# A change to a kernel

A Trainium2 kernel in raw Bass. Each change is traced through the code before it is run; then its result is given, and at the end why.

## The inputs

From the reference program:

~~~python
kernel_name = 'mk_gnn_resnorm_d2_gnn_r16_2f83c0'
~~~

The reference program's inputs, by name, type and shape:

~~~text
x: float32 [2500, 128]
src: int32 [82500]
dst: int32 [82500]
edge_attr_100: float32 [82500, 100]
edge_weight: float32 [82500]
L0_gnn_mlp_w1: float32 [6, 100, 128]
L0_gnn_mlp_b1: float32 [6, 128]
L0_gnn_mlp_w2: float32 [6, 128, 128]
L0_gnn_mlp_b2: float32 [6, 128]
L0_gnn_conv_w1: float32 [6, 128, 128]
L0_gnn_conv_w2: float32 [6, 128, 128]
L0_gnn_conv_b2: float32 [6, 128]
L0_gnn_lin_w: float32 [6, 128, 128]
L0_gnn_lin_b: float32 [6, 128]
L1_gnn_W1: float32 [3, 128, 128]
L1_gnn_b1: float32 [3, 128]
L1_gnn_W2: float32 [3, 128, 128]
L1_gnn_b2: float32 [3, 128]
L1_gnn_eps: float32 [3]
~~~

## The kernel

This version passes the check below. Parts that the changes do not touch are left out, as marked.

~~~python
import concourse.bass as bass
from concourse import mybir
from contextlib import ExitStack
import math
P = 128
N = 2500
E = 82500
F = 128
G = 100
L0 = 6
L1 = 3
TPG = 4
GE = TPG * P
M = 4
U = 24
J = U // M
NIT = 7
# ... lines 18 to 20 left out
NQ_GROUPS = NIT * J * (M - 1)
# ... lines 22 to 27 left out
assert J * (M - 1) % RS == 0
BG = -(-REAL // (L0 * NIT))
BT = BG * TPG
NG = BG * L0 * NIT
# ... lines 32 to 38 left out
WIN, PWIN = 32, 128
KMAX = N // WIN + 1
FILL_CHUNK, FILL_FIRST = 4, 14
CH = 512
NCH = -(-N // CH)
NP = NCH * CH
START_MAX = N
NCOL = N + WIN
AGG = N + PWIN
NB = NP // P
PAD = 2 * TPG
LEAD = M
# ... lines 51 to 56 stand in the diff
RANK_BLOCKS = 3
RANK_CHUNKS = [(b, min(b + RANK_BLOCKS, BLOCKS)) for b in range(0, BLOCKS, RANK_BLOCKS)]
CUTOFF = 10.0
LN2 = math.log(2.0)
XCLAMP = 40.0
# ... lines 62 to 66 left out
NW_CW2, NW_LIN, NW_NEXT, NW_CB2, NW_LB, NW_N = 0, F, 2 * F, 3 * F, 3 * F + 1, 3 * F + 2
# ... lines 68 to 76 left out
def gnn_program(nc, xT_d, srcc_d, dst_d, plan_d, ew_d, attr_d, rec_d, edge_w_d, b2_d, first_w_d, node_w_d, gin_w_d,
# ... lines 78 to 85 left out
    with ExitStack() as ctx:
# ... lines 87 to 90 left out
        def sem(name):
            return ctx.enter_context(nc.semaphore(name))
        def slot_sems(name, n=M):
            return [sem(f"{name}{i}") for i in range(n)]
        hT = sb("hT", [P, NP])
        aggT = sb("aggT", [P, AGG])
# ... lines 97 to 101 left out
        half_col = sb("half_col", [P, 1])
# ... lines 103 to 111 left out
        node_w = sb("node_w", [P, NW_N])
        cb2_ln2 = sb("cb2_ln2", [P, 1])
# ... lines 114 to 191 left out
        stage = rows[:, 0:NCH, :]
# ... lines 193 to 201 left out
        xc = sb("xc", [P, 2, GE])
# ... lines 203 to 206 left out
        hid = sb("hid", [P, 3, GE])
        lg = msg
# ... lines 209 to 214 left out
        ps_h, ps_w, (ps_a, ps_g) = (psum(name, 2) for name in ("ps_h", "ps_w", "ps_a"))
        ps_turn = [ps_a, ps_g]
        ps_rank = ps_h + ps_w + ps_turn
        ps_pair = ctx.enter_context(nc.psum_tensor("ps_pair", [P, 1024], f32))
        ps_t = [ps_pair[:, 0:512], ps_pair[:, 512:1024]]
# ... lines 220 to 232 left out
        edge_w_in, node_w_in, gin_w_in = sem("edge_w_in"), sem("node_w_in"), sem("gin_w_in")
# ... lines 234 to 242 left out
        mm2_done, msg_done, agg_done, add_done = (slot_sems(s) for s in
# ... lines 244 to 246 left out
        select_done, picked_done = sem("select_done"), sem("picked_done")
# ... lines 248 to 254 left out
            ("hi_done", "mid_done", "lo_done", "agg_sum", "agg_in"))
        proj_done, proj_copied = sem("proj_done"), sem("proj_copied")
        n_prod1, n_clamp, n_exp, n_act, n_ssp, n_prod2 = (sem(s) for s in
# ... lines 258 to 263 stand in the diff
        ln_dev, ln_sq, ln_var, ln_newton, ln_log, ln_inv, ln_done, ln_keep = (sem(s) for s in
            ("ln_dev", "ln_sq", "ln_var", "ln_newton", "ln_log", "ln_inv", "ln_done", "ln_keep"))
        out_done = sem("out_done")
# ... lines 267 to 270 left out
        table_rows = [t.rearrange("(c j p) f -> c p j f", j=CH // P, p=P) for t in table_d]
        def load_starts(engine, starts, first, most):
            return nc.values_load_multi_w_load_instructions(starts[0:1, bass.ds(first, TPG)], engines=(engine,),
# ... lines 274 to 292 left out
        class Uses:
# ... lines 294 to 304 left out
            def value(self, u):
                return self.reg(J, u // M + 1 + PRIME)
# ... lines 307 to 310 left out
            def wait_step(self, sem, u):
                self.eng.wait_ge(sem, self.reg(U, u + 1))
# ... lines 313 to 316 left out
            def wait_attr(self, u):
                self.eng.wait_ge(attr_in[u % AS], self.reg(J, u // M + 1, 16))
            def wait_select(self, u):
                self.eng.wait_ge(select_in[u // M % 2], self.reg(J // 2, u // M // 2 + 1, 16))
        def wait_rows(eng, done, it, u):
            use = use_of(u)
            last = (NIT - 1) * J * (M - 1)
            absent = [sum(TPG - gathers_of(last + a) for a in range(J * (M - 1)) if a % RS == use % RS and a <= b) * 16
                      for b in (J * (M - 1), use)]
            each = J * (M - 1) // RS * TPG * 16
# ... lines 327 to 330 left out
            eng.wait_ge(rows_in[use % RS], eng.snap(done * (NIT * each - absent[0]) + it * each + landed))
        def tiles_at(i):
            return [q for q in range(BT) if COUNT_STEP[q] == i]
        def nodes_in(c):
# ... lines 335 to 340 stand in the diff
            eng.wait_ge(counts_ready, 1)
            return eng.value_load(most_edges_i[0:1, 0:1], min_val=0, max_val=COUNT_MAX + 1)
        block = ctx.enter_context(nc.Block())
        @block.sync
        def _(sp):
# ... lines 346 to 350 left out
            sp.dma_start(hT[:, :], xT_d).then_inc(first_in, 16)
# ... lines 352 to 357 left out
            sp.dma_start(node_w[:, :], node_w_d[0]).then_inc(node_w_in, 16)
# ... lines 359 to 361 left out
            for c in range(CLEARS):
                sp.dma_start(zeros[:, c, :], aggT[:, 0:PT * REC // CLEARS]).then_inc(perm_clear, 16)
# ... lines 364 to 382 left out
            K = load_passes(sp)
            def node_rows(half, rows_stored, rows_used):
                sp.wait_ge(table_in, rows_stored)
                sp.wait_ge(mm2_done[(U - 1) % M], rows_used)
                sp.dma_start(table.rearrange("p (b f) -> p b f", f=F), table_blocks[half]).then_inc(node_rows_in, 16)
            def edge_loads(layer):
                half = sp.snap(layer & 1)
# ... lines 390 to 414 left out
            with sp.Fori(0, L0) as layer:
                edge_loads(layer)
                with sp.If(layer < L0 - 1):
                    sp.wait_ge(add_done[(U - 1) % M], (layer + 1) * (K * (NIT * J)) + PRIME)
                    edge_weights(layer + 1)
            sp.wait_ge(add_done[(U - 1) % M], L0 * (K * (NIT * J)) + PRIME)
            sp.dma_start(xT, xT_d).then_inc(x_in, 16)
            sp.wait_ge(node_w_in, 16 * (L0 + 1))
            sp.wait_ge(proj_done, (L0 + 1) * NCH)
# ... lines 424 to 428 left out
        def _(pool):
            pool.memset(half_pi[:, :], math.pi / 2).then_inc(consts_set, 1)
            pool.memset(half_col[:, :], 0.5).then_inc(consts_set, 1)
# ... lines 432 to 442 left out
            pool.sem_inc(gate, 1)
# ... lines 444 to 453 left out
            K = load_passes(pool)
            def gather(layer, half):
                pool.wait_ge(table_in, layer * (16 * NCH) + 16 * NCH)
                pool.sem_inc(gate, 1)
                with pool.Fori(0, K) as k:
                    for it in range(NIT):
                        uses = Uses(pool, layer * (K * NIT) + k * NIT + it)
                        for u in range(U):
# ... lines 462 to 466 left out
                            pool.sem_inc(gate, 1)
# ... lines 468 to 476 left out
            with pool.If(most > COUNT_MAX):
                each = load_each_passes(pool)
                with pool.Fori(0, L1) as g:
                    pool.wait_ge(table_in, g * (16 * NCH) + (L0 + 2) * (16 * NCH))
                    pool.sem_inc(gate, 1)
                    with pool.Fori(0, each) as k:
                        with pool.Fori(0, EACH) as t:
# ... lines 484 to 487 left out
                            pool.sem_inc(gate, 1)
# ... lines 489 to 492 left out
        def _(pe):
            for s in mm1_done + mm2_done + agg_done + [select_done]:
                pe.sem_inc(s, PRIME)
            for s in tile_counted:
                pe.sem_inc(s, 1)
            def project(d, c, m, copied):
                pe.wait_ge(proj_copied, copied)
                for j in range(CH // P):
                    mm = pe.matmul(ps_t[d % 2][:, j * P:(j + 1) * P], hT[:, c * CH + j * P:c * CH + (j + 1) * P],
                                   m, start=True, stop=True)
                mm.then_inc(proj_done, 1)
# ... lines 504 to 509 left out
            for i in range(2 * len(RANK_CHUNKS)):
                first, end = RANK_CHUNKS[i % len(RANK_CHUNKS)]
# ... lines 512 to 517 left out
            for g in range(NP_GROUPS):
# ... lines 519 to 525 left out
                for t in range(TPG):
                    mm = pe.matmul(ps_w[g % 2][:, t * P:(t + 1) * P], xc[:, g % 2, t * P:(t + 1) * P], ident,
                                   start=True, stop=True)
                mm.then_inc(perm_turned, 1)
            pe.wait_ge(perm_kept, NP_GROUPS)
            K = load_passes(pe)
            def select_rows(uses, it, u, layer):
# ... lines 533 to 536 left out
                uses.wait_permuted(picked_done, u - M)
                for t in range(TPG):
                    mm = pe.matmul(ps_g[:, t * F:(t + 1) * F], select[:, u // M % 2, t * P:(t + 1) * P],
                                   table[:, bass.ds(starts[t], F)], start=True, stop=True)
                mm.then_inc(select_done, 1)
            def second_product(uses, it, u, layer):
# ... lines 543 to 546 left out
                for t in range(TPG):
                    mm = pe.matmul(ps_w[u % 2][:, t * F:(t + 1) * F], hid[:, u % 2, t * P:(t + 1) * P],
                                   edge_w[:, EW_W2:EW_W2 + F], start=False, stop=(t == TPG - 1), skip_group_check=True)
                mm.then_inc(mm2_done[u % M], 1)
            def aggregate(uses, u):
# ... lines 552 to 554 left out
                uses.wait(add_done, u - 1)
                for t in range(TPG):
                    if permuted(u):
                        mm = pe.matmul(ps_a[:, t * PWIN:(t + 1) * PWIN], msg[:, u % 2, t * F:(t + 1) * F], phot[:, t, :],
                                       start=True, stop=True)
                    else:
                        mm = pe.matmul(ps_a[:, 0:WIN], msg[:, u % 2, t * F:(t + 1) * F], hot[:, (u % M - 1) * TPG + t, :],
                                       start=(t == 0), stop=(t == TPG - 1))
                mm.then_inc(agg_done[u % M], 1)
            def count_tile(uses, q):
# ... lines 565 to 568 left out
                for first in range(0, NB * WIN, 512):
                    end = min(first + 512, NB * WIN)
                    pe.matmul(ps_c[:, first:end], low_hot[:, q % 2, :], pair_hot[:, q % 2, first:end],
# ... lines 572 to 574 left out
            def chunk_prod1(start, done):
                pe.wait_ge(proj_copied, done + (NCH + 1))
                pe.matmul(ps_t[0], node_w[:, NW_CW2:NW_CW2 + F], aggT[:, bass.ds(start, CH)],
                          start=True, stop=True).then_inc(n_prod1, 1)
            def chunk_prod2(done):
                pe.wait_ge(n_ssp, done)
                pe.matmul(ps_t[1], node_w[:, NW_LIN:NW_LIN + F], step_one, start=True, stop=True
                          ).then_inc(n_prod2, 1)
            def chunk_project(done):
                pe.wait_ge(h_done, done)
                for j in range(CH // P):
                    mm = pe.matmul(ps_t[0][:, j * P:(j + 1) * P], step_one[:, j * P:(j + 1) * P],
                                   node_w[:, NW_NEXT:NW_NEXT + F], start=True, stop=True)
                mm.then_inc(proj_done, 1)
            def prime(layer):
                pe.wait_ge(edge_w_in, layer * 32 + 32)
                pe.wait_ge(b1_set, layer + 1)
                pe.wait_ge(h_kept, layer * NCH + 1)
                for j in range(2):
                    for t in range(TPG):
                        mm = pe.matmul(ps_w[j][:, t * F:(t + 1) * F], ones_row[:, :], b2_row[:, :], start=(t == 0),
                                       stop=(t == TPG - 1), skip_group_check=True)
                mm.then_inc(primed, 1)
# ... lines 598 to 626 stand in the diff
                with pe.Fori(0, K) as k:
                    with pe.Fori(0, NIT) as it:
                        uses = Uses(pe, layer * (K * NIT) + k * NIT + it).ready(-1, -5)
                        early_step = load_early(pe, it)
                        for i in range(U):
                            uses.wait_attr(i)
                            uses.wait(ssp_done, i - 2)
                            pe.matmul(ps_h[i % 2][:, :], edge_w[0:G1, EW_W1:EW_W1 + F], attr[:, i % AS, :],
                                      start=True, stop=True).then_inc(mm1_done[i % M], 1)
                            if i >= 2:
                                second_product(uses, it, i - 2, layer)
                            else:
                                with pe.If(it > 0):
                                    second_product(uses, it, i - 2, layer)
                                if i == 1:
                                    with pe.If(k * NIT + it < 1):
                                        keep_turning(FILL_FIRST)
                            if i == 3:
                                with pe.If(early_step > 0):
                                    chunk_project(layer * NCH + load_early(pe, it, 1))
                            for q in tiles_at(i - 1):
                                count_tile(uses, q)
                            if i >= 4:
                                aggregate(uses, i - 4)
                            else:
                                with pe.If(it > 0):
                                    aggregate(uses, i - 4)
                            if i == 0:
                                with pe.If(early_step > 0):
                                    early = load_early(pe, it, 1)
                                    pe.wait_ge(node_w_in, layer * 16 + 16)
                                    uses.wait(add_done, -1 - ADD_LAG)
                                    uses.wait_count(count_added, -1)
# ... lines 660 to 675 stand in the diff
                    pe.wait_ge(ln_done, r * NCH + c + 1 - len(ps_dev))
                pe.matmul(ps_dev[c % len(ps_dev)], centring, col(hT, c), start=True, stop=False)
                pe.matmul(ps_dev[c % len(ps_dev)], centring, col(xT, c), start=False, stop=True).then_inc(ln_dev, 1)
            def variance(r, c):
                pe.wait_ge(ln_sq, r * NCH + c + 1)
                if r:
                    pe.wait_ge(h_done, (r * L1 + L0) * NCH)
                if c >= 2:
                    pe.wait_ge(ln_done, r * NCH + c - 1)
                pe.matmul(ps_w[c % 2][:, :], mean_mat[:, :], lg[:, c % 2, :], start=True, stop=True).then_inc(ln_var, 1)
            def sum_counts(c):
                if c >= 2:
                    pe.wait_ge(total_seen, c - 1)
                pe.matmul(ps_turn[c % 2][:, 0:nodes_in(c)], ones_mat[:, :], counts[:, NB, c * CH:c * CH + nodes_in(c)],
# ... lines 690 to 702 left out
            pe.wait_ge(x_in, 16)
            pe.wait_ge(centring_set, 1)
            pe.wait_ge(proj_copied, (L0 + 1) * NCH + 2)
            layer_norm(0)
# ... lines 707 to 717 stand in the diff
                          start=True, stop=True).then_inc(n_prod2, 1)
            def turn(g, c):
                if c >= 2 or not isinstance(g, int):
                    pe.wait_ge(staged, g * NCH + c - 1)
                for j in range(CH // P):
                    mm = pe.matmul(ps_turn[c % 2][:, j * P:(j + 1) * P], hT[:, c * CH + j * P:c * CH + (j + 1) * P],
                                   ident[:, :], start=True, stop=True)
                mm.then_inc(turned, 1)
            def sums(g, c, r, blocks):
                for b in blocks:
                    first, last = (r, b) == (0, 0), (r, b) == (2, NB - 1)
                    if c == 0 and b % (CH // P) == 0:
                        pe.wait_ge((hi_done, mid_done, lo_done)[r], g * NCH + b // (CH // P) + 1)
                    if first:
                        pe.wait_ge(agg_in, g * NCH + c + 1)
                    mm = pe.matmul(ps_t[c % 2][:, 0:nodes_in(c)], parts[r][:, b * P:(b + 1) * P],
                                   counts[:, b, c * CH:c * CH + nodes_in(c)], start=first, stop=last)
                    if last:
                        mm.then_inc(agg_sum, 1)
            most = load_most_edges(pe)
            with pe.If(most > COUNT_MAX):
                each = load_each_passes(pe)
                with pe.Fori(0, L1) as g:
                    for c in range(NCH):
                        pe.wait_ge(ln_done, NCH)
                        pe.wait_ge(h_done, g * NCH + L0 * NCH)
                        project(c, c, ident[:, :], g * NCH + (L0 + 1) * NCH + c + 1)
                    with pe.Fori(0, each) as k:
                        with pe.Fori(0, EACH) as t:
                            n = pe.snap(g * (each * EACH) + k * EACH + t)
# ... lines 748 to 757 left out
            with pe.Else():
# ... lines 759 to 762 left out
                with pe.Fori(0, L1) as g:
                    early, late = range(0, NB - CH // P), range(NB - CH // P, NB)
                    sums(g, 0, 0, early)
                    pe.wait_ge(h_done, (g + L0) * NCH)
# ... lines 767 to 771 left out
                    for c in range(1, NCH + 1):
# ... lines 773 to 780 left out
                        if c < NCH:
                            sums(g, c, 2, range(NB // 2))
                            pe.wait_ge(h_done, (g + L0) * NCH + c)
# ... lines 784 to 787 left out
            for c in range(NCH):
# ... lines 789 to 791 left out
                for j in range(CH // P):
                    mm = pe.matmul(ps_turn[c % 2][:, j * P:(j + 1) * P], hT[:, c * CH + j * P:c * CH + (j + 1) * P],
                                   ident[:, :], start=True, stop=True)
                mm.then_inc(out_prod, 1)
        @block.scalar
        def _(act):
            act.preload_act_table_set("natural_log_exp_and_others")
            act.sem_inc(proj_copied, 2)
            for s in log_done + seeded + [picked_done]:
                act.sem_inc(s, PRIME)
            def store(rows_of_chunk, c, copies, half):
                def to(table):
                    act.wait_ge(proj_copied, copies + 2)
                    act.dma_start(table_rows[table][bass.ds(c, 1)].rearrange("c p j f -> (c p) j f"),
                                  rows_of_chunk.rearrange("p (j f) -> p j f", f=F)).then_inc(table_in, 16)
                if isinstance(half, int):
                    to(half)
                else:
                    with act.If(half > 0):
                        to(1)
                    with act.Else():
                        to(0)
            def project(table, d, c, half):
                act.wait_ge(proj_done, table * NCH + d + 1)
                act.copy(stage[:, c, :], ps_t[d % 2]).then_inc(proj_copied, 1)
# ... lines 817 to 821 left out
            act.activation(cut[:, :], cut[:, :], ACT.Sin, bias=half_pi[:, :], scale=-math.pi / CUTOFF
                           ).then_inc(cosine_done, 1)
            act.preload_act_table_set("natural_log_exp_and_others")
            for g in range(NP_GROUPS):
# ... lines 826 to 828 left out
                act.copy(ex[0:REC, g % 2, :], ps_h[g % 2][0:REC, :])
                act.copy(msg[:, g % 2, :], ps_w[g % 2][:, :]).then_inc(perm_kept, 1)
            K = load_passes(act)
            def chunk_softplus(done):
                act.wait_ge(n_clamp, done)
                act.activation(step_one, step_one, ACT.Exp).then_inc(n_exp, 1)
                act.wait_ge(n_exp, done)
                act.activation(step_one, step_one, ACT.Ln, bias=half_col[:, :], scale=0.5).then_inc(n_act, 1)
            def chunk_store(c, done, half):
                act.wait_ge(proj_done, done + NCH)
                act.wait_ge(table_in, (done + (NCH - 1)) * 16)
                act.copy(stage_one, ps_t[0]).then_inc(proj_copied, 1)
                store(stage_one, c, done + NCH, half)
            def keep_picked(uses, v):
                uses.wait_permuted(select_done, v)
                uses.wait(msg_done, v - M)
                act.copy(picked, ps_g[:, :]).then_inc(picked_done, 1)
            def seed(uses, v):
# ... lines 847 to 862 stand in the diff
                act.wait_ge(primed, layer + 1)
                act.copy(seed_rows[:, :], ps_w[0][:, 0:F]).then_inc(seed_kept, 1)
                act.wait_ge(seed_kept, layer + 1)
                with act.Fori(0, K) as k:
                    with act.Fori(0, NIT) as it:
                        uses = Uses(act, layer * (K * NIT) + k * NIT + it)
                        uses.ready(-1, -5)
                        early_step = load_early(act, it)
# ... lines 871 to 877 stand in the diff
                                    chunk_store(act.snap(early - 1), layer * NCH + early, next_half)
                            uses.wait(mm1_done, u)
                            act.activation(xc[:, u % 2, :], ps_h[u % 2][:, :], ACT.Exp).then_inc(exp_done, 1)
                            uses.wait_step(exp_done, u)
                            act.activation(xc[:, u % 2, :], xc[:, u % 2, :], ACT.Ln, bias=half_col[:, :]
# ... lines 883 to 886 left out
                                seed(uses, u - 1)
                            else:
                                with act.If(it > 0):
# ... lines 890 to 899 stand in the diff
                              ).then_inc(node_w_in, 16)
            act.wait_ge(table_in, (L0 + 1) * NCH * 16)
            def layer_norm(r):
                for c in range(NCH + 3):
                    if c < NCH:
# ... lines 905 to 907 left out
                        act.activation(lg[:, c % 2, :], ps_dev[c % len(ps_dev)], ACT.Square).then_inc(ln_sq, 1)
                    if 1 <= c <= NCH:
# ... lines 910 to 913 left out
                        act.activation(ex[:, d % 2, :], ps_w[d % 2][:, :], ACT.Ln, bias=eps_col[:, :]
                                       ).then_inc(ln_log, 1)
                        act.wait_ge(ln_log, r * NCH + d + 1)
                        act.activation(ex[:, d % 2, :], ex[:, d % 2, :], ACT.Exp, scale=-0.5).then_inc(ln_inv, 1)
                    if c >= 3 and r == 0:
                        act.wait_ge(ln_done, c - 2)
# ... lines 920 to 928 stand in the diff
                act.wait_ge(turned, g * NCH + c + 1)
                if not isinstance(g, int):
                    act.wait_ge(lo_done, g * NCH + c + 1 - NCH)
                act.copy(stage[:, c, :], ps_turn[c % 2][:, :]).then_inc(staged, 1)
            act.sem_inc(agg_in, 2)
            act.sem_inc(agg_sum, 1)
            most = load_most_edges(act)
            with act.If(most > COUNT_MAX):
                with act.Fori(0, L1) as g:
                    for c in range(NCH):
                        project(g + (L0 + 1), c, c, 0)
                    act.sem_inc(agg_in, NCH)
# ... lines 941 to 943 left out
            with act.Else():
                for c in range(NCH - 1):
                    keep_turned(0, c)
                with act.Fori(0, L1) as g:
                    for c in range(NCH + 1):
                        if c == NCH - 1:
                            act.wait_ge(turned, g * NCH + NCH)
                            act.copy(stage[:, c, :], ps_turn[c % 2][:, :]).then_inc(staged, 1)
                        if c < NCH:
                            act.wait_ge(agg_sum, g * NCH + 1)
                            act.wait_ge(staged, g * NCH + c + 1)
                            act.copy(col(hi, c), stage[:, c, :]).then_inc(hi_done, 1)
                        if c >= 1:
                            act.wait_ge(rest_done, g * NCH + c)
                            act.copy(col(mid, c - 1), stage[:, c - 1, :]).then_inc(mid_done, 1)
# ... lines 959 to 971 left out
            for c in range(NCH):
                act.wait_ge(out_prod, c + 1)
                act.copy(stage[:, c, :], ps_turn[c % 2][:, :]).then_inc(out_copied, 1)
                act.wait_ge(out_copied, c + 1)
                full = min((N - c * CH) // P, CH // P)
                act.dma_start(out_d[c * CH:c * CH + full * P, :].rearrange("(j p) f -> p j f", p=P),
                              stage[:, c, 0:full * F].rearrange("p (j f) -> p j f", f=F)).then_inc(out_done, 16)
# ... lines 979 to 984 left out
        def _(dve):
            for s in ssp_done + msg_done + add_done + part_added + [hot_equal, hot_done]:
                dve.sem_inc(s, PRIME)
            for s in tile_hot + [count_added]:
                dve.sem_inc(s, 1)
            dve.sem_inc(each_add, 1)
            dve.sem_inc(gin_w_free, 1)
            dve.sem_inc(h_kept, 1)
            dve.memset(aggT[:, :], 0.0).then_inc(agg_clear, 1)
# ... lines 994 to 1056 left out
            for c, (first, end) in enumerate(RANK_CHUNKS):
                i = c + len(RANK_CHUNKS)
                dve.wait_ge(rank_sum, i + 1)
                dve.tensor_tensor(running[:, first * RT:end * RT], running[:, first * RT:end * RT],
                                  ps_rank[i % len(ps_rank)][:, 0:(end - first) * RT], ALU.subtract).then_inc(rank_used, 1)
# ... lines 1062 to 1156 left out
            dve.sem_inc(ready, 1)
            dve.wait_ge(counts_clear, CLEAR_PARTS)
            K = load_passes(dve)
# ... lines 1160 to 1162 left out
            def match(u):
                if permuted(u):
                    first = u % U // M * TPG
# ... lines 1166 to 1175 left out
            def add_window(uses, u, it):
                if permuted(u):
                    starts = load_starts(mybir.EngineType.DVE, pbase_i, it * (J * TPG) + (u // M * TPG + PAD), START_MAX)
                    uses.wait(agg_done, u)
                    uses.wait(add_done, u - 1)
                    for t in range(TPG):
# ... lines 1182 to 1184 left out
                        dve.tensor_tensor(window, window, ps_a[:, t * PWIN:(t + 1) * PWIN], ALU.add
                                          ).then_inc(part_added[t] if t < TPG - 1 else add_done[u % M], 1)
                else:
# ... lines 1188 to 1190 left out
                    uses.wait(add_done, u - 1)
                    dve.tensor_tensor(window, window, ps_a[:, 0:WIN], ALU.add).then_inc(add_done[u % M], 1)
            def message(uses, turn, it, u):
                match(u)
                uses.wait(mm2_done, u)
                if permuted(u):
                    uses.wait_permuted(picked_done, u)
# ... lines 1198 to 1201 left out
                dve.tensor_tensor(msg[:, u % 2, :], ps_w[u % 2][:, :], gathered, ALU.mult).then_inc(msg_done[u % M], 1)
# ... lines 1203 to 1251 left out
            def iteration_slices(it, n):
                first, pfirst = it * ((U - J) * TPG), it * (J * TPG)
                dve.tensor_copy(rel_now[:, :], rel[:, bass.ds(first, (U - J) * TPG)]).then_inc(slices_set, 1)
                dve.tensor_copy(cut_now[:, :], cut[:, bass.ds(first, (U - J) * TPG)]).then_inc(slices_set, 1)
                dve.tensor_copy(prel_now[:, :], prel[:, bass.ds(pfirst, J * TPG)]).then_inc(slices_set, 1)
                dve.tensor_copy(pcut_now[:, :], pcut[:, bass.ds(pfirst, J * TPG)]).then_inc(slices_set, 1)
                dve.wait_ge(slices_set, n * 4 + 4)
            def chunk_clamp(done):
                dve.wait_ge(n_prod1, done)
                dve.tensor_scalar(step_one, ps_t[0], node_w[:, NW_CB2:NW_CB2 + 1], XCLAMP, ALU.add, ALU.min
                                  ).then_inc(n_clamp, 1)
            def chunk_ssp(done):
# ... lines 1264 to 1271 stand in the diff
                                             in1=hT[:, bass.ds(start, CH)], op0=ALU.add, op1=ALU.add
                                             ).then_inc(signal, 1)
# ... lines 1274 to 1297 stand in the diff
                                  ).then_inc(cb2_set, 1)
                clear_shift(layer)
                with dve.Fori(0, K) as k:
# ... lines 1301 to 1303 left out
                    window_starts(layer * K + k)
                    with dve.Fori(0, NIT) as it:
                        n = dve.snap(layer * (K * NIT) + k * NIT + it)
                        uses = Uses(dve, n)
                        uses.ready(-1, -5)
                        turn = layer * K + k
                        counted = dve.snap(layer * NIT + it)
                        early_step = load_early(dve, it)
                        for i in range(U):
                            if i >= 5:
                                add_window(uses, i - 5, it)
                            else:
                                with dve.If(it > 0):
# ... lines 1317 to 1322 left out
                            uses.wait(mm2_done, i - 2)
                            dve.scalar_tensor_tensor(out=hid[:, i % 2, :], in0=xc[:, i % 2, :], scalar=LOG_MAX,
                                                     in1=ps_h[i % 2][:, :], op0=ALU.min, op1=ALU.max
# ... lines 1326 to 1339 stand in the diff
                                count_slices_now(counted, n)
                            for q in tiles_at(i):
                                count_hot(uses, q, n)
                            for q in tiles_at(i - 2):
                                if q % TPG == TPG - 1:
                                    add_counts(uses, q // TPG, counted)
                    uses = Uses(dve, layer * (K * NIT) + k * NIT + (NIT - 1))
                    for i in range(U, U + 5):
# ... lines 1348 to 1357 stand in the diff
            def layer_norm(r):
                for d in range(NCH):
                    dve.wait_ge(ln_inv, r * NCH + d + 1)
                    y, v, step = ex[:, d % 2, :], ps_w[d % 2][:, :], xc[:, d % 2, :]
# ... lines 1362 to 1370 left out
                    dve.tensor_tensor(col(hT, d), ps_dev[d % len(ps_dev)], step, ALU.mult).then_inc(ln_done, 1)
            dve.tensor_tensor(centring, ident, mean_mat[:, :], ALU.subtract).then_inc(centring_set, 1)
            for c in range(NCH):
                dve.wait_ge(total_summed, c + 1)
                dve.tensor_reduce(most_edges[:, c:c + 1], ps_turn[c % 2][:, 0:nodes_in(c)], AX.X, ALU.max
# ... lines 1376 to 1383 left out
                dve.wait_ge(gin_w_in, g * 16 + 16)
                dve.tensor_scalar(eps1[:, :], gin_w[:, GW_EPS:GW_EPS + 1], 1.0, None, ALU.add).then_inc(eps1_set, 1)
            def gin_z(g, c):
# ... lines 1387 to 1397 stand in the diff
            with dve.If(most > COUNT_MAX):
                each = load_each_passes(dve)
                with dve.Fori(0, L1) as g:
                    set_eps1(g)
                    dve.memset(aggT[:, :], 0.0).then_inc(agg_clear, 1)
                    clear_shift(g + L0)
                    with dve.Fori(0, each) as k:
                        dve.wait_ge(eps1_set, g + 1)
                        dve.wait_ge(agg_clear, g + (L0 + 1))
                        dve.wait_ge(shift_set, g + (L0 + 1))
                        window_starts(L0 * K + g * each + k)
                        with dve.Fori(0, EACH) as t:
                            n = dve.snap(g * (each * EACH) + k * EACH + t)
                            start = dve.value_load(base_i[0:1, bass.ds((t >> 2) + LEAD, 1)], min_val=0, max_val=START_MAX)
                            window_ready(L0 * K + g * each + k)
# ... lines 1413 to 1417 left out
                            window = aggT[:, bass.ds(start, WIN)]
# ... lines 1419 to 1425 left out
                    dve.wait_ge(h_done, (g + L0 + 1) * NCH)
                    dve.sem_inc(gin_w_free, 1)
            with dve.Else():
                with dve.Fori(0, L1) as g:
# ... lines 1430 to 1442 left out
                    dve.wait_ge(h_done, (g + L0 + 1) * NCH)
                    dve.sem_inc(gin_w_free, 1)
            layer_norm(1)
def kernel(x, src, dst, edge_attr_100, edge_weight, L0_gnn_mlp_w1, L0_gnn_mlp_b1, L0_gnn_mlp_w2, L0_gnn_mlp_b2,
# ... lines 1447 to 1467 left out
    for c, it in enumerate(EARLY_AT):
# ... lines 1469 to 1480 left out
    node_w = np.concatenate([arr(L0_gnn_conv_w2), arr(L0_gnn_lin_w), next_w, arr(L0_gnn_conv_b2)[:, :, None],
                             arr(L0_gnn_lin_b)[:, :, None]], axis=2)
    node_w = np.concatenate([node_w, node_w[:1]])
# ... lines 1484 to 1498 left out
~~~

## The check

Each version is built for the chip and then run in the instruction-level simulator with its race detector on. The run must end, and the outputs must be finite and agree with the reference within bounds. A version can fail by a data race, a semaphore race, a deadlock, NaN or inf, wrong values, a read of memory that it has not written, or a refusal by the build. The simulator fills memory that was never written with NaN and refuses most reads of bytes that still belong to an earlier tile. The race detector takes semaphore waits and drains, with what follows from them, as order. Queue order serves between TensorE's matmuls and transposes, except in the row-tile case below; on another engine it does not order a compute instruction's write after an earlier compute instruction's read, whatever the distance. It also counts as data races, when nothing orders them, two engines on one PSUM bank and 32-partition quadrant, reads included; two matmuls from different row tiles of one tiling mode into one bank and quadrant; and two Pool instructions in which different Q7 cores both read or both write the same 16 partitions, the cores being counted from each operand's start partition. A wait on an engine's compute instruction covers its earlier compute instructions. Most reads of SBUF or PSUM bytes last written under another tensor's name are refused, padding included.

## Change 1, to the kernel above

~~~diff
--- before.py
+++ after.py
@@ -51,6 +51,9 @@
 PRIME = 2
 EARLY_AT = [3, 5, 6]
 EARLY = len(EARLY_AT)
+HALF = CH // 2
+NLATE = 2 * (NCH - EARLY)
+STEPS = EARLY + NLATE
 ADD_LAG = 6
 COUNT_MAX = 255
 LOW = P
@@ -258,6 +261,7 @@
             ("n_prod1", "n_clamp", "n_exp", "n_act", "n_ssp", "n_prod2"))
         turned, staged, rest_done = sem("turned"), sem("staged"), sem("rest_done")
         out_prod, out_copied = sem("out_prod"), sem("out_copied")
+        half_h, half_proj, half_copied = sem("half_h"), sem("half_proj"), sem("half_copied")
         x_in, h_kept = sem("x_in"), sem("h_kept")
         h_done, agg_clear, z_done = sem("h_done"), sem("agg_clear"), sem("z_done")
         centring_set = sem("centring_set")
@@ -335,6 +339,12 @@
             return min(CH, N - c * CH)
         def col(t, c):
             return t[:, c * CH:(c + 1) * CH]
+        def half_of(t, i):
+            return t[:, i % 2, i // 2 * HALF:(i // 2 + 1) * HALF]
+        def bank_half(banks, i):
+            return banks[i % 2][:, i // 2 * HALF:(i // 2 + 1) * HALF]
+        def late_col(t, i):
+            return t[:, EARLY * CH + i * HALF:EARLY * CH + (i + 1) * HALF]
         def load_early(eng, it, least=0):
             return eng.value_load(early_now[0:1, bass.ds(it, 1)], min_val=least, max_val=EARLY)
         def load_most_edges(eng):
@@ -598,29 +608,47 @@
             def keep_turning(n):
                 for i in range(n):
                     pe.matmul(ps_g[:, 0:GE], ones_mat[:, :], still[:, :].broadcast_to([P, GE]), start=True, stop=True)
-            def late_chunks(layer, first):
-                pe.wait_ge(picked_done, (layer + 1) * (K * (NIT * J)) + PRIME)
-                pe.wait_ge(node_w_in, layer * 16 + 16)
-                pe.wait_ge(add_done[(U - 1) % M], (layer + 1) * (K * (NIT * J)) + PRIME)
-                for c in range(first, NCH + 2):
-                    if c < NCH:
-                        if c >= first + 2:
-                            pe.wait_ge(n_ssp, layer * NCH + c - 1)
+            def chunks_behind_edges(layer):
+                for c in range(EARLY + 2):
+                    if c < EARLY:
+                        if c >= 2:
+                            pe.wait_ge(n_ssp, layer * STEPS + c - 1)
                         pe.matmul(ps_h[c % 2][:, :], node_w[:, NW_CW2:NW_CW2 + F], col(aggT, c),
                                   start=True, stop=True).then_inc(n_prod1, 1)
-                        if c == NCH - 1:
-                            keep_turning(FILL_CHUNK)
                     d = c - 1
-                    if first <= d < NCH:
-                        pe.wait_ge(n_ssp, layer * NCH + d + 1)
-                        if d >= first + 2:
+                    if 0 <= d < EARLY:
+                        pe.wait_ge(n_ssp, layer * STEPS + d + 1)
+                        if d >= 2:
                             pe.wait_ge(h_done, layer * NCH + d - 1)
                         pe.matmul(ps_w[d % 2][:, :], node_w[:, NW_LIN:NW_LIN + F], hid[:, d % 2, :],
                                   start=True, stop=True).then_inc(n_prod2, 1)
                     d = c - 2
-                    if d >= first:
+                    if d >= 0:
                         pe.wait_ge(h_done, layer * NCH + d + 1)
                         project(d, d, node_w[:, NW_NEXT:NW_NEXT + F], layer * NCH + NCH + d + 1)
+            def project_half(layer, i):
+                c, half = EARLY + i // 2, i % 2
+                pe.wait_ge(half_h, layer * NLATE + i + 1)
+                if half == 0:
+                    pe.wait_ge(proj_copied, layer * NCH + NCH + c + 1)
+                for j in range(half * 2, half * 2 + 2):
+                    mm = pe.matmul(ps_t[c % 2][:, j * P:(j + 1) * P], hT[:, c * CH + j * P:c * CH + (j + 1) * P],
+                                   node_w[:, NW_NEXT:NW_NEXT + F], start=True, stop=True)
+                mm.then_inc(proj_done if half else half_proj, 1)
+            def late_halves(layer):
+                pe.wait_ge(n_ssp, layer * STEPS + EARLY)
+                pe.wait_ge(h_done, layer * NCH + EARLY)
+                for i in range(NLATE + 2):
+                    if i < NLATE:
+                        pe.matmul(bank_half(ps_h, i), node_w[:, NW_CW2:NW_CW2 + F], late_col(aggT, i),
+                                  start=True, stop=True).then_inc(n_prod1, 1)
+                    d = i - 1
+                    if 0 <= d < NLATE:
+                        pe.wait_ge(n_ssp, layer * STEPS + EARLY + d + 1)
+                        pe.matmul(bank_half(ps_w, d), node_w[:, NW_LIN:NW_LIN + F], half_of(hid, d),
+                                  start=True, stop=True).then_inc(n_prod2, 1)
+                    if i >= 2:
+                        project_half(layer, i - 2)
             pe.wait_ge(early_set, 1)
             with pe.Fori(0, L0) as layer:
                 prime(layer)
@@ -660,16 +688,18 @@
                                     chunk_prod1(pe.snap(early * CH - CH), layer * NCH + early)
                             if i == 2:
                                 with pe.If(early_step > 0):
-                                    chunk_prod2(layer * NCH + load_early(pe, it, 1))
+                                    chunk_prod2(layer * STEPS + load_early(pe, it, 1))
                     uses = Uses(pe, layer * (K * NIT) + k * NIT + (NIT - 1))
                     for i in range(U, U + 4):
                         if i - 2 < U:
                             second_product(uses, NIT - 1, i - 2, layer)
                         aggregate(uses, i - 4)
-                with pe.If(load_early(pe, NIT - 1) > 0):
-                    late_chunks(layer, EARLY)
-                with pe.Else():
-                    late_chunks(layer, 0)
+                pe.wait_ge(picked_done, (layer + 1) * (K * (NIT * J)) + PRIME)
+                pe.wait_ge(node_w_in, layer * 16 + 16)
+                pe.wait_ge(add_done[(U - 1) % M], (layer + 1) * (K * (NIT * J)) + PRIME)
+                with pe.If(load_early(pe, NIT - 1) < 1):
+                    chunks_behind_edges(layer)
+                late_halves(layer)
             def centre(r, c):
                 pe.wait_ge(h_done, (r * L1 + L0) * NCH - (NCH - 1 - c) * r)
                 if c >= len(ps_dev):
@@ -707,11 +737,11 @@
             def gin_prod1(g, c):
                 pe.wait_ge(z_done, g * NCH + c + 1)
                 if c >= 2:
-                    pe.wait_ge(n_act, (g + L0) * NCH + c - 1)
+                    pe.wait_ge(n_act, g * NCH + L0 * STEPS + c - 1)
                 pe.matmul(ps_h[c % 2][:, :], gin_w[:, GW_W1:GW_W1 + F], xc[:, c % 2, :],
                           start=True, stop=True).then_inc(n_prod1, 1)
             def gin_prod2(g, c):
-                pe.wait_ge(n_act, (g + L0) * NCH + c + 1)
+                pe.wait_ge(n_act, g * NCH + L0 * STEPS + c + 1)
                 if c >= 2:
                     pe.wait_ge(h_done, (g + L0) * NCH + c - 1)
                 pe.matmul(ps_w[c % 2][:, :], gin_w[:, GW_W2:GW_W2 + F], hid[:, c % 2, :],
@@ -847,16 +877,36 @@
                 uses.wait(msg_done, v - 2)
                 act.copy(ps_w[v % 2][:, :].rearrange("p (t f) -> p t f", f=F),
                          seed_rows[:, :].unsqueeze(1).broadcast_to([P, TPG, F])).then_inc(seeded[v % M], 1)
-            def late_chunks(layer, first, next_half):
-                for c in range(first, NCH + 2):
-                    if c < NCH:
-                        act.wait_ge(n_clamp, layer * NCH + c + 1)
+            def chunks_behind_edges(layer, next_half):
+                for c in range(EARLY + 2):
+                    if c < EARLY:
+                        act.wait_ge(n_clamp, layer * STEPS + c + 1)
                         act.activation(xc[:, c % 2, :], xc[:, c % 2, :], ACT.Exp).then_inc(n_exp, 1)
-                        act.wait_ge(n_exp, layer * NCH + c + 1)
+                        act.wait_ge(n_exp, layer * STEPS + c + 1)
                         act.activation(lg[:, c % 2, :], xc[:, c % 2, :], ACT.Ln, bias=half_col[:, :], scale=0.5
                                        ).then_inc(n_act, 1)
-                    if c >= first + 2:
+                    if c >= 2:
                         project(layer + 1, c - 2, c - 2, next_half)
+            def keep_half(layer, i, next_half):
+                c = EARLY + i // 2
+                if i % 2 == 0:
+                    act.wait_ge(half_proj, layer * (NLATE // 2) + i // 2 + 1)
+                    act.copy(stage[:, c, 0:HALF], ps_t[c % 2][:, 0:HALF]).then_inc(half_copied, 1)
+                else:
+                    act.wait_ge(proj_done, layer * NCH + NCH + c + 1)
+                    act.copy(stage[:, c, HALF:CH], ps_t[c % 2][:, HALF:CH]).then_inc(proj_copied, 1)
+                    act.wait_ge(half_copied, layer * (NLATE // 2) + i // 2 + 1)
+                    store(stage[:, c, :], c, layer * NCH + NCH + c + 1, next_half)
+            def late_halves(layer, next_half):
+                for i in range(NLATE + 2):
+                    if i < NLATE:
+                        act.wait_ge(n_clamp, layer * STEPS + EARLY + i + 1)
+                        act.activation(half_of(xc, i), half_of(xc, i), ACT.Exp).then_inc(n_exp, 1)
+                        act.wait_ge(n_exp, layer * STEPS + EARLY + i + 1)
+                        act.activation(half_of(lg, i), half_of(xc, i), ACT.Ln, bias=half_col[:, :], scale=0.5
+                                       ).then_inc(n_act, 1)
+                    if i >= 2:
+                        keep_half(layer, i - 2, next_half)
             act.wait_ge(early_set, 1)
             with act.Fori(0, L0) as layer:
                 next_half = act.snap((layer + 1) & 1)
@@ -871,7 +921,7 @@
                         for u in range(U):
                             if u == 1:
                                 with act.If(early_step > 0):
-                                    chunk_softplus(layer * NCH + load_early(act, it, 1))
+                                    chunk_softplus(layer * STEPS + load_early(act, it, 1))
                             if u == 3:
                                 with act.If(early_step > 0):
                                     early = load_early(act, it, 1)
@@ -890,10 +940,9 @@
                                     seed(uses, u - 1)
                     uses = Uses(act, layer * (K * NIT) + k * NIT + (NIT - 1))
                     seed(uses, U - 1)
-                with act.If(load_early(act, NIT - 1) > 0):
-                    late_chunks(layer, EARLY, next_half)
-                with act.Else():
-                    late_chunks(layer, 0, next_half)
+                with act.If(load_early(act, NIT - 1) < 1):
+                    chunks_behind_edges(layer, next_half)
+                late_halves(layer, next_half)
                 act.wait_ge(proj_done, layer * NCH + 2 * NCH)
                 act.wait_ge(h_kept, layer * NCH + NCH + 1)
                 act.dma_start(node_w[:, :], node_w_d[bass.ds(layer + 1, 1)].rearrange("a p t -> (a p) t")
@@ -920,9 +969,9 @@
                         act.copy(col(xT, c - 3), col(hT, c - 3)).then_inc(ln_keep, 1)
             layer_norm(0)
             def gin_relu(g, c):
-                act.wait_ge(n_prod1, (g + L0) * NCH + c + 1)
+                act.wait_ge(n_prod1, g * NCH + L0 * STEPS + c + 1)
                 if c >= 2:
-                    act.wait_ge(n_prod2, (g + L0) * NCH + c - 1)
+                    act.wait_ge(n_prod2, g * NCH + L0 * STEPS + c - 1)
                 act.activation(hid[:, c % 2, :], ps_h[c % 2][:, :], ACT.Relu,
                                bias=gin_w[:, GW_B1:GW_B1 + 1]).then_inc(n_act, 1)
             def keep_turned(g, c):
@@ -1264,8 +1313,8 @@
                 dve.wait_ge(n_act, done)
                 dve.scalar_tensor_tensor(out=step_one, in0=ps_t[0], scalar=cb2_ln2[:, :],
                                          in1=step_one, op0=ALU.add, op1=ALU.max).then_inc(n_ssp, 1)
-            def chunk_h(start, done):
-                dve.wait_ge(n_prod2, done)
+            def chunk_h(start, done, second):
+                dve.wait_ge(n_prod2, second)
                 dve.wait_ge(h_kept, done)
                 for out, signal in ((step_one, h_done), (hT[:, bass.ds(start, CH)], h_kept)):
                     dve.scalar_tensor_tensor(out=out, in0=ps_t[1], scalar=node_w[:, NW_LB:NW_LB + 1],
@@ -1274,24 +1323,44 @@
             def after_edges(layer):
                 with dve.If(layer < L0 - 1):
                     prepare_edge_weights(layer + 1)
-            def late_chunks(layer, first):
-                for c in range(first, NCH + 2):
-                    if c < NCH:
-                        dve.wait_ge(n_prod1, layer * NCH + c + 1)
+            def chunks_behind_edges(layer):
+                for c in range(EARLY + 2):
+                    if c < EARLY:
+                        dve.wait_ge(n_prod1, layer * STEPS + c + 1)
                         dve.tensor_scalar(xc[:, c % 2, :], ps_h[c % 2][:, :], node_w[:, NW_CB2:NW_CB2 + 1],
                                           XCLAMP, ALU.add, ALU.min).then_inc(n_clamp, 1)
-                    if first + 1 <= c <= NCH:
+                    if 1 <= c <= EARLY:
                         d = c - 1
-                        dve.wait_ge(n_act, layer * NCH + d + 1)
+                        dve.wait_ge(n_act, layer * STEPS + d + 1)
                         dve.scalar_tensor_tensor(out=hid[:, d % 2, :], in0=ps_h[d % 2][:, :], scalar=cb2_ln2[:, :],
                                                  in1=lg[:, d % 2, :], op0=ALU.add, op1=ALU.max).then_inc(n_ssp, 1)
-                    if c >= first + 2:
+                    if c >= 2:
                         d = c - 2
                         h = col(hT, d)
-                        dve.wait_ge(n_prod2, layer * NCH + d + 1)
+                        dve.wait_ge(n_prod2, layer * STEPS + d + 1)
                         dve.scalar_tensor_tensor(out=h, in0=ps_w[d % 2][:, :], scalar=node_w[:, NW_LB:NW_LB + 1], in1=h,
                                                  op0=ALU.add, op1=ALU.add).then_inc(h_done, 1)
-                dve.sem_inc(h_kept, NCH - first)
+                dve.sem_inc(h_kept, EARLY)
+            def late_halves(layer):
+                for i in range(NLATE + 2):
+                    if i < NLATE:
+                        dve.wait_ge(n_prod1, layer * STEPS + EARLY + i + 1)
+                        dve.tensor_scalar(half_of(xc, i), bank_half(ps_h, i), node_w[:, NW_CB2:NW_CB2 + 1],
+                                          XCLAMP, ALU.add, ALU.min).then_inc(n_clamp, 1)
+                    if 1 <= i <= NLATE:
+                        d = i - 1
+                        dve.wait_ge(n_act, layer * STEPS + EARLY + d + 1)
+                        dve.scalar_tensor_tensor(out=half_of(hid, d), in0=bank_half(ps_h, d), scalar=cb2_ln2[:, :],
+                                                 in1=half_of(lg, d), op0=ALU.add, op1=ALU.max).then_inc(n_ssp, 1)
+                    if i >= 2:
+                        d = i - 2
+                        h = late_col(hT, d)
+                        dve.wait_ge(n_prod2, layer * STEPS + EARLY + d + 1)
+                        dve.scalar_tensor_tensor(out=h, in0=bank_half(ps_w, d), scalar=node_w[:, NW_LB:NW_LB + 1], in1=h,
+                                                 op0=ALU.add, op1=ALU.add).then_inc(half_h, 1)
+                dve.wait_ge(half_h, layer * NLATE + NLATE)
+                dve.sem_inc(h_done, NCH - EARLY)
+                dve.sem_inc(h_kept, NCH - EARLY)
             with dve.Fori(0, L0) as layer:
                 dve.wait_ge(node_w_in, layer * 16 + 16)
                 dve.tensor_scalar(cb2_ln2[:, :], node_w[:, NW_CB2:NW_CB2 + 1], -LN2, None, ALU.add
@@ -1326,14 +1395,14 @@
                                                      ).then_inc(ssp_done[i % M], 1)
                             if i == 0:
                                 with dve.If(early_step > 0):
-                                    chunk_clamp(layer * NCH + load_early(dve, it, 1))
+                                    chunk_clamp(layer * STEPS + load_early(dve, it, 1))
                             if i == 1:
                                 with dve.If(early_step > 0):
-                                    chunk_ssp(layer * NCH + load_early(dve, it, 1))
+                                    chunk_ssp(layer * STEPS + load_early(dve, it, 1))
                             if i == 2:
                                 with dve.If(early_step > 0):
                                     early = load_early(dve, it, 1)
-                                    chunk_h(dve.snap(early * CH - CH), layer * NCH + early)
+                                    chunk_h(dve.snap(early * CH - CH), layer * NCH + early, layer * STEPS + early)
                                 window_ready(layer * K + k)
                                 uses.wait(msg_done, -1)
                                 iteration_slices(it, n)
@@ -1348,10 +1417,9 @@
                         add_window(uses, i - 5, NIT - 1)
                         if i - 3 < U:
                             message(uses, layer * K + k, NIT - 1, i - 3)
-                with dve.If(load_early(dve, NIT - 1) > 0):
-                    late_chunks(layer, EARLY)
-                with dve.Else():
-                    late_chunks(layer, 0)
+                with dve.If(load_early(dve, NIT - 1) < 1):
+                    chunks_behind_edges(layer)
+                late_halves(layer)
                 after_edges(layer)
                 with dve.If(layer < L0 - 1):
                     dve.memset(aggT[:, :], 0.0).then_inc(agg_clear, 1)
@@ -1387,11 +1455,11 @@
                 dve.wait_ge(eps1_set, g + 1)
                 dve.wait_ge(agg_in, g * NCH + c + 3)
                 if c >= 2:
-                    dve.wait_ge(n_prod1, (g + L0) * NCH + c - 1)
+                    dve.wait_ge(n_prod1, g * NCH + L0 * STEPS + c - 1)
                 dve.scalar_tensor_tensor(out=xc[:, c % 2, :], in0=col(hT, c), scalar=eps1[:, :],
                                          in1=col(aggT, c), op0=ALU.mult, op1=ALU.add).then_inc(z_done, 1)
             def gin_h(g, c):
-                dve.wait_ge(n_prod2, (g + L0) * NCH + c + 1)
+                dve.wait_ge(n_prod2, g * NCH + L0 * STEPS + c + 1)
                 dve.tensor_scalar(col(hT, c), ps_w[c % 2][:, :], gin_w[:, GW_B2:GW_B2 + 1], None, ALU.add
                                   ).then_inc(h_done, 1)
             most = load_most_edges(dve)
~~~

### Trace

1. The diff, in order.
 - Constants: NCH = 5, CH = 512, so `HALF` = 256, `NLATE` = 4, `STEPS` = 7.
 - New semaphores `half_h`, `half_proj`, `half_copied`.
 - New views `half_of`, `bank_half`, `late_col`.
 - TensorE: `chunks_behind_edges` (chunks 0 to 2), `project_half`, `late_halves`; banks `ps_h`, `ps_w`, `ps_t`; bases `layer * STEPS`.
 - TensorE edge loop: `chunk_prod2` rebased; the three waits at the layer's end hoisted out of the branch.
 - TensorE GIN waits on `n_act` rebased to `L0 * STEPS`.
 - ScalarE: `chunks_behind_edges`, `keep_half`, `late_halves`, rebased `chunk_softplus` and `gin_relu`.
 - VectorE: `chunk_h` takes `second`; the two late functions; `chunk_clamp`, `chunk_ssp` and the GIN waits rebased.

2. Are the counts consistent? Per layer `n_prod1`, `n_clamp`, `n_exp`, `n_act`, `n_ssp` and `n_prod2` each rise by 3 (early steps or the fallback) plus 4 halves, 7 = `STEPS`. After six layers the value is 42 = `L0 * STEPS`, and GIN adds 5 per g, as `g * NCH + L0 * STEPS` says. `h_done` rises by 3 and then by `sem_inc(h_done, NCH - EARLY)` = 2, so 5. `h_kept` rises by 3 and 2, so 5. `proj_done` and `proj_copied` rise by 3 and one per odd half, so 5. The counts agree.

3. Does `sem_inc(h_done, 2)` announce too early? `dve.wait_ge(half_h, layer * NLATE + NLATE)` stands before it and needs all four hT writes, so h is complete. In `chunks_behind_edges`, `sem_inc(h_kept, EARLY)` follows an hT write whose end is not awaited, but the visible readers at a layer's end need `layer * NCH + NCH + 1`, which only the later `sem_inc` after the `half_h` wait supplies. Closed.

4. Do the halves overlap in SBUF? `half_of(t, i)` gives i=0: row 0, 0:256; i=1: row 1, 0:256; i=2: row 0, 256:512; i=3: row 1, 256:512. The four are disjoint in `xc`, `lg` and `hid`. `late_col` gives columns 1536, 1792, 2048 and 2304, ending at 2560 = NP. Reuse from the fallback: chunk 2 used row 0 of `xc`, and VectorE waited for `n_act` 3 before its third ssp, which precedes the first late clamp. `lg` row 0 is rewritten by ScalarE after a late `n_clamp`, issued after that ssp read; a wait on the clamp covers it. Closed.

5. `ps_h` banks on TensorE. Trip i=0 writes `ps_h[0]` low; i=1 writes `ps_h[1]` low, then waits for `n_ssp` base+1. Trip i=2 writes `ps_h[0]` high: VectorE's reads of the low half (clamp 0 and ssp 0) end by that `n_ssp`. VectorE at i=2 clamps half 2 after `n_prod1`, so the writer has finished. Trip i=3 writes `ps_h[1]` high after `n_ssp` base+2, which closes reads of half 1. No bank is shared at one time here.

6. `ps_w` banks. Half 0 goes to `ps_w[0]` low, half 1 to `ps_w[1]` low. Half 2 (`ps_w[0]` high) is issued at i=3, after `project_half(layer, 0)` at i=2 waited for `half_h` 1, which ends VectorE's read of `ps_w[0]`. Half 3, at i=4, follows `half_h` 2 from `project_half(layer, 1)`. The half-bank split is guarded in both groups.

7. `ps_t` on entry. c=3 uses `ps_t[1]`, c=4 uses `ps_t[0]`. For layer 0, c=3 the wait is `proj_copied` ≥ 9: 2 initial, 5 from the first projection, 2 chunks. In the fallback chunk 1, the last user of `ps_t[1]`, is copied. On the early path `chunk_h` reads `ps_t[1]` twice and only the first read signals `h_done`, so is the second read covered? TensorE waits for the last `add_done`, which VectorE signals later than both reads, and the wait covers earlier instructions. Entry is closed.

8. `ps_t` between the two halves of one chunk. TensorE's `project_half` for i=0 writes `ps_t[1]` columns 0:256 and increments `half_proj`. For i=1 it writes `ps_t[1]` columns 256:512. ScalarE's `keep_half` for i=0 runs `act.copy(stage[:, c, 0:HALF], ps_t[c % 2][:, 0:HALF])` after `half_proj` 1. `ps_pair` is [P, 1024] fp32, and 512 fp32 columns are one 2 KiB bank, so both halves of `ps_t[1]` lie in one bank and on all four quadrants. What keeps the odd-half matmuls from that copy?

9. The waits in front of the odd half, at trip i=3 of `late_halves`: `n_ssp` base+3 (half 2) and `half_h` 2. The `proj_copied` wait is inside `if half == 0:` and is skipped. No TensorE line waits for `half_copied`; only ScalarE does, before `store`.

10. Could another chain imply it? `n_ssp` for half 2 needs `n_act` for half 2, which is ScalarE's Ln in trip i=2. ScalarE then issues `keep_half(layer, 0, ...)` at the end of that same trip, after the Ln, so the Ln's completion does not imply the copy. `half_h` 2 comes from VectorE trip i=3, which needs `n_prod1` 4, `n_act` for half 2 and `n_prod2` 2; none comes after the copy. In the other direction, the copy waits only for `half_proj` 1, so it may start before or after the odd-half matmuls. The two are unordered.

11. The Trainium skill's PSUM page says a TensorE write and a ScalarE read on one bank and quadrant collide even at disjoint columns, and that the hardware does not stall. The check counts the pair as a data race. The case repeats for c=4: TensorE at i=5 writes `ps_t[0]` high after `half_h` 4, while ScalarE at i=4 copies `ps_t[0]` low. ScalarE's four Exp/Ln pairs are all complete before that copy, so nothing later can order it. It occurs in every layer, on both the early path and the fallback.

12. The remaining edits, briefly. `store` waits for `half_copied` and for `proj_copied` 11 at layer 0, c=3 (2 + 5 + 4), so its DMA reads a complete row. `keep_half` waits for `proj_done` on the odd half, matching its increment. The hoisted TensorE waits stand before both branches. No wait cycle appears: TensorE's waits point to VectorE and ScalarE steps that do not wait on a later TensorE trip.

13. Forecast: counts, SBUF halves, `ps_h` and `ps_w` hold. The pair in steps 8 to 10 lacks order on every schedule, from layer 0 on, while no deadlock or wrong index was found. The race detector should report a PSUM bank conflict between the odd-half projection and the copy of the even half.

Verdict before the run: it fails with a data race (chance of passing: 4 in 100).

### Result

The version failed with a data race.

~~~text
PsumBankConflict: PSUM bank conflict (core 0): PE WRITE(ps_pair) and the earlier Activation READ(ps_pair) both use PSUM bank 7, partitions 0-31, and nothing orders them: the earlier instruction is Activation instruction #661 and engine PE is only synchronized with Activation instructions through #660.
Prior Instruction I-8035 : ACT TensorCopy wait:S[half_proj]>=R[Activation_tmp_8032] out=[dt.float32@rows_set+1536:[[3072, 128], [1, 256]]] in=[dt.float32@ps_pair_set+512:[[1024, 128], [1, 256]]]  update:S[half_copied]++1
Current Instruction I-6585 :  PE Matmult wait:S[half_h]>=R[PE_tmp_6582] out=[dt.float32@ps_pair_set+768:[[1024, 128], [1, 128]]] in=[dt.float32@node_w_set+256:[[386, 128], [1, 128]], dt.float32@hT_set+1792:[[2560, 128], [1, 128]]] start_tensor_calc=True stop_tensor_calc=True tile_size=(128, 128) tile_position=(0, 0) 
~~~

## Trying a fix

Steps 8 to 10 found this. PE's write at `ps_pair` +768 is the odd half of `project_half`, waiting only on `half_h`; Activation instruction #661 reads +512, the even half. PE is ordered through #660. The odd half must wait for `half_copied`, for chunks 3 and 4 alike.

~~~diff
--- before.py
+++ after.py
@@ -632,4 +632,6 @@
                 if half == 0:
                     pe.wait_ge(proj_copied, layer * NCH + NCH + c + 1)
+                else:
+                    pe.wait_ge(half_copied, layer * (NLATE // 2) + i // 2 + 1)
                 for j in range(half * 2, half * 2 + 2):
                     mm = pe.matmul(ps_t[c % 2][:, j * P:(j + 1) * P], hT[:, c * CH + j * P:c * CH + (j + 1) * P],
~~~

`half_copied` rises by two a layer, so the wait asks for 1 and 2 at layer 0, the copies of chunks 3 and 4. Each copy needs only `half_proj` and ScalarE's trips 2 or 4, whose clamps depend on TensorE products already issued, so no cycle arises. The odd copy already waits for `proj_done`, and the next chunk uses the other bank. The remaining risk is a second fault on a left-out line that this race hid. Chance of passing: 88 in 100.

The patched version passed the check.

The run confirms that one added wait removes the reported conflict and that no other fault shows; the patched version was not run on a chip. The patch cures the fault. It gives up the overlap of the odd-half projection with the even-half copy, which one bank does not allow. "trips 2 or 4, whose clamps" is false: trip 4 fails `if i < NLATE` and waits for no clamp.

## Why change 1 failed

The rule is the check's: two engines on one PSUM bank and quadrant need an order, reads included. Before the change, `project` filled all 512 columns before `proj_done`, ScalarE copied them after it, and the `proj_copied` wait guarded the bank's next use.

A run on a chip could go wrong: the Trainium skill's PSUM page reports error 1004 and mostly wrong read data when a TensorE write overlaps a ScalarE read there.

The trace in hindsight. Steps 8 to 10 decided it and hold. Step 10 followed `half_h` 2 back to half 2's Ln in ScalarE's trip i=2 and found the copy issued after it. The failing run settles only the chunk 3 pair. The chunk 4 pair of step 11 was not named there; the wait in the patched version orders both. The first report came before any later fault could show, so it did not settle the counts of step 2. The patched version ran to its end with those counts and passed, which supports them.

To carry over. When a tile that was written and copied whole is split into halves for pipelining, check whether both halves stay in one PSUM bank and 32-partition quadrant, and whether the second half's matmul and the other engine's copy of the first are ordered, in either direction; disjoint columns do not separate them.
